# A change to a kernel

A Trainium2 kernel in raw Bass. Each change is traced through the code before it is run; then its result is given, and at the end why.

## The inputs

From the reference program:

~~~python
kernel_name = 'mk_hybrid_d2_jaxref_r8_6f8600'
~~~

The reference program's inputs, by name, type and shape:

~~~text
L0_attn_a_hidden_states: float32 [4, 512, 256]
L0_attn_a_W_qkv: float32 [256, 6144]
L0_attn_a_conv_w: float32 [6144, 1, 4]
L0_attn_a_W_z: float32 [256, 2048]
L0_attn_a_W_b: float32 [256, 16]
L0_attn_a_W_a: float32 [256, 16]
L0_attn_a_dt_bias: float32 [16]
L0_attn_a_A_log: float32 [16]
L0_attn_a_norm_weight: float32 [128]
L0_attn_a_W_out: float32 [2048, 256]
L0_attn_b_A_log: float32 [256, 16]
L0_attn_b_D: float32 [256]
L0_attn_b_W_x: float32 [96, 256]
L0_attn_b_W_dt: float32 [256, 64]
L0_attn_b_b_dt: float32 [256]
L0_ffn_router_w: float32 [256, 8]
L0_ffn_gate_w: float32 [8, 256, 256]
L0_ffn_up_w: float32 [8, 256, 256]
L0_ffn_down_w: float32 [8, 256, 256]
L0_ffn_shared_gate_w: float32 [256, 256]
L0_ffn_shared_up_w: float32 [256, 256]
L0_ffn_shared_down_w: float32 [256, 256]
L1_attn_a_global_tokens: float32 [1, 16, 256]
L1_attn_a_ln_scale: float32 [256]
L1_attn_a_ln_bias: float32 [256]
L1_attn_a_Wq: float32 [256, 256]
L1_attn_a_Wk: float32 [256, 256]
L1_attn_a_Wv: float32 [256, 256]
L1_attn_a_Wo: float32 [256, 256]
L1_attn_b_wq: float32 [256, 256]
L1_attn_b_wk: float32 [256, 256]
L1_attn_b_wv: float32 [256, 256]
L1_attn_b_wo: float32 [256, 256]
L1_attn_b_bo: float32 [256]
L1_ffn_gate_w: float32 [256, 32]
L1_ffn_w_gate: float32 [32, 256, 96]
L1_ffn_w_up: float32 [32, 256, 96]
L1_ffn_w_down: float32 [32, 96, 256]
~~~

## The kernel

This version passes the check below. Parts that the changes do not touch are left out, as marked.

~~~python
from collections import namedtuple
from contextlib import ExitStack, contextmanager
import concourse.bass as bass
from concourse import mybir
from concourse.alu_op_type import AluOpType as ALU
ACT = mybir.ActivationFunctionType
F32 = mybir.dt.float32
F32R = mybir.dt.float32r
BF16 = mybir.dt.bfloat16
U8 = mybir.dt.uint8
U32 = mybir.dt.uint32
AX_X = mybir.AxisListType.X
# ... lines 13 to 16 left out
P = 128
BATCH, SEQ, D = 4, 512, 256
TOKENS = BATCH * SEQ
TILES = TOKENS // P
BT = SEQ // P
KD = D // P
BANK = 512
NEG = -1.0e30
@contextmanager
def signals(nc, names):
    with ExitStack() as st:
        sems = {n: st.enter_context(nc.semaphore(n)) for n in names.split()}
        yield named(**sems)
        for s in sems.values():
            nc.sync.sem_clear(s)
        nc.all_engine_barrier()
# ... lines 33 to 39 left out
    def settle(self, n=None):
        if self.n:
            self.eng.wait_ge(self.sem, self.n if n is None else n)
def make_constants(nc, mem, sb):
    c = Constants()
    c.ident = sb("ident", [P, P], F32)
# ... lines 46 to 78 left out
def layer_norm(nc, sb_in, c, psum, src, normed, normed_t, scale_bias=None, parts=None, aside=None):
# ... lines 80 to 85 left out
        more, also = aside or ("", None)
        s = st.enter_context(signals(nc, "dve_step var_ready std_ready scales_ready even_ready odd_ready turned copied high_ready " + more))
        block = st.enter_context(nc.Block())
# ... lines 89 to 170 left out
def load_input(nc, c, x, zeros, src, slots):
    QB, G = 80, 16
# ... lines 173 to 175 left out
    with signals(nc, "loaded cleared zeroed pool_step") as s, nc.Block() as block:
# ... lines 177 to 180 left out
        def _(pool):
# ... lines 182 to 196 left out
            for j in range(7):
# ... lines 198 to 200 left out
                step(nc.gpsimd.affine_select(out=own, in_=own, compare_op=ALU.is_ge, fill=NEG, base=-G,
                                             pattern=[[-1, n]], channel_multiplier=1))
                step.settle()
                step(nc.gpsimd.affine_select(out=own, in_=own, compare_op=ALU.is_ge, fill=NEG, base=G + 31,
                                             pattern=[[1, n]], channel_multiplier=-1))
                step.settle()
                if j == 0:
                    step(nc.gpsimd.affine_select(out=own, in_=own, compare_op=ALU.is_ge, fill=NEG, base=-G - 31,
                                                 pattern=[[0, n]], channel_multiplier=1))
                    step.settle()
                step(nc.gpsimd.affine_select(out=own, in_=own, compare_op=ALU.is_ge, fill=NEG, base=P - 2,
                                             pattern=[[0, n]], channel_multiplier=-1))
                step.settle()
            step(nc.gpsimd.affine_select(out=mask_t[:, :], in_=mask_t[:, :], compare_op=ALU.is_ge, fill=0.0, base=-G,
                                         pattern=[[0, SEQ]], channel_multiplier=1))
# ... lines 216 to 240 left out
def experts_top1(nc, c, psum, x, normed, w, moved, turn):
    E, NB = 8, TOKENS // BANK
    SLOTS = TILES + E - 1
    EARLY = 3
    ALL = KD * 512 + 2 * D
    BY_POOL = 4
    I32 = mybir.dt.int32
    with ExitStack() as st:
        def sb(name, shape, dt):
            return st.enter_context(nc.sbuf_tensor(f"{name}{nc.next_id()}", shape, dt))
        tokens = [sb("tokens" + a, [P, KD, TOKENS], F32R) for a in "hl"]
        raw = sb("raw", [P, 2, ALL], F32)
        parts = [sb("experts" + a, [P, E + 1, ALL], F32R) for a in "hl"]
        router = sb("router", [P, KD, E], F32)
        router_p = sb("router_p", [P, KD, 2, E], F32R)
# ... lines 256 to 261 left out
        chosen_b = sb("chosen_b", [P, TILES, E], BF16)
# ... lines 263 to 274 left out
        product = sb("product", [P, BANK], F32)
# ... lines 276 to 283 left out
        def part(a, i):
# ... lines 285 to 306 left out
        layer_norm(nc, sb, c, psum, x, normed, None, parts=tokens,
                   aside=("router_in even_in odd_in pool_step", first_experts))
        with signals(nc, "even_in odd_in high_ready pool_low dve_low dve_step logits_ready max_ready exp_ready "
# ... lines 310 to 365 left out
            def _(pe):
# ... lines 367 to 375 left out
                def up(u):
# ... lines 377 to 379 left out
                    cols = slice(n * BANK, (n + 1) * BANK)
# ... lines 381 to 388 left out
                def down(n):
# ... lines 390 to 399 left out
                    mm.then_inc(s.down_ready, 1)
# ... lines 401 to 408 left out
                def counts():
                    pe.wait_ge(s.chosen_ready, 1)
# ... lines 411 to 420 left out
                    mm.then_inc(s.count_ready, 1)
                shared(0, EARLY, counts)
                pe.wait_ge(s.added, EARLY)
# ... lines 424 to 437 left out
                def chosen(a, j, lo, hi):
                    return parts[a][:, bass.ds(names_now[j], 1), lo:hi].rearrange("p a n -> p (a n)")
                def gate_up(j):
                    pe.wait_ge(s.x_ready, j + 1)
                    if j >= 2:
                        pe.wait_ge(s.product_ready, j - 1)
# ... lines 444 to 449 left out
                def turn_hidden(j):
                    pe.wait_ge(s.product_ready, j + 1)
# ... lines 452 to 482 left out
            def _(act):
                def high(i):
                    if i >= 2:
                        act.wait_ge(s.odd_in if i % 2 else s.even_in, 16 * (i // 2))
                    nc.scalar.activation(part(0, i), raw[:, i % 2, :], ACT.Copy).then_inc(s.high_ready, 1)
                def gated(u):
                    act.wait_ge(s.up_ready, u + 1)
                    if u >= 2:
                        act.wait_ge(s.hidden_ready, u - 1)
# ... lines 492 to 494 left out
                act.wait_ge(s.max_ready, 1)
                nc.scalar.activation(score[:, :], score[:, :], ACT.Exp, scale=-1.0).then_inc(s.exp_ready, 1)
# ... lines 497 to 514 left out
                for j in range(SLOTS + 2):
                    if j + 1 < SLOTS:
                        x_high(j + 1)
                    if j < SLOTS:
                        act.wait_ge(s.gate_up_ready, j + 1)
                        if j >= 2:
                            act.wait_ge(s.product_ready, j - 1)
                        nc.scalar.activation(silu[:, j % 2, 0:D], psum[:, j % 2, 0:D], ACT.Silu)\
                            .then_inc(s.silu_ready, 1)
# ... lines 524 to 539 left out
            def _(dve):
                step = Chain(dve, s.dve_step)
                dve.wait_ge(s.logits_ready, 1)
# ... lines 543 to 550 left out
                nc.vector.tensor_copy(score[:, :], top[:, :, 0]).then_inc(s.max_ready, 1)
# ... lines 552 to 556 left out
                nc.vector.tensor_tensor(chosen_b[:, :, :], names[:, None, :].to_broadcast([P, TILES, E]),
                                        index_f[:, :, None].to_broadcast([P, TILES, E]), ALU.is_equal)\
                    .then_inc(s.chosen_ready, 1)
                dve.wait_ge(s.exp_ready, 1)
# ... lines 561 to 567 left out
                dve.wait_ge(s.count_ready, 1)
                dve.wait_ge(s.chosen_ready, 1)
# ... lines 570 to 599 left out
                def hidden(u):
                    n, f = divmod(u, 2)
                    dve.wait_ge(s.gated, u + 1)
                    if n >= 1:
                        dve.wait_ge(s.down_ready, n)
                    if u >= 1:
                        dve.wait_ge(s.hidden_ready, u)
                    step(nc.vector.tensor_tensor(product[:, :], silu[:, u % 2, :], psum[:, 2 + u % 2, :], ALU.mult))
                    step.settle()
                    step(nc.vector.tensor_copy(work[0][:, f, :], product[:, :]))
                    step.settle()
                    nc.vector.tensor_tensor(work[1][:, f, :], product[:, :], work[0][:, f, :], ALU.subtract)\
                        .then_inc(s.hidden_ready, 1)
                def add(n):
                    dve.wait_ge(s.down_ready, n + 1)
                    for k in range(2):
                        xm = x[:, 4 * n + 2 * k:4 * n + 2 * k + 2, :].rearrange("p m d -> p (m d)")
                        ins = nc.vector.tensor_tensor(xm, psum[:, 4 + 2 * (n % 2) + k, :], xm, ALU.add)
                    ins.then_inc(s.added, 1)
                def low(i):
                    dve.wait_ge(s.high_ready, i)
                    nc.vector.tensor_tensor(part(1, i), raw[:, i % 2, :], part(0, i), ALU.subtract)\
                        .then_inc(s.dve_low, 1)
                for u in range(2 * EARLY):
# ... lines 624 to 626 left out
                    if u >= 2 and BY_POOL + u - 1 <= E:
                        low(BY_POOL + u - 1)
                add(EARLY - 1)
                for i in range(BY_POOL + 2 * EARLY - 1, E + 1):
                    low(i)
                def x_low(j):
                    dve.wait_ge(s.x_high, j + 1)
                    nc.vector.tensor_tensor(x_parts[1][:, j % 2, :], psum[:, 2 + j % 2, 0:D], x_parts[0][:, j % 2, :],
                                            ALU.subtract).then_inc(s.x_ready, 1)
                x_low(0)
                for j in range(SLOTS + 1):
                    if j + 1 < SLOTS:
                        x_low(j + 1)
                    if j < SLOTS:
                        dve.wait_ge(s.silu_ready, j + 1)
                        if j >= 2:
                            dve.wait_ge(s.h_turned, j - 1)
                        nc.vector.tensor_tensor(product[:, (j % 2) * D:(j % 2 + 1) * D], silu[:, j % 2, 0:D],
                                                psum[:, j % 2, D:2 * D], ALU.mult).then_inc(s.product_ready, 1)
                    if j >= 1:
                        k = j - 1
                        dve.wait_ge(s.h_high, k + 1)
                        nc.vector.tensor_tensor(h_parts[1][:, k % 2, :], psum[:, 4 + k % 2, 0:D],
                                                h_parts[0][:, k % 2, :], ALU.subtract).then_inc(s.h_ready, 1)
# ... lines 651 to 655 left out
                for g in range(4):
                    dve.wait_ge(back[g], 64 * (turn + 1))
                    if g >= EARLY:
                        dve.wait_ge(s.added, g + 1)
# ... lines 660 to 663 left out
def experts_top8(nc, c, psum, x, normed, w):
    E, I, NB = 32, 96, TOKENS // BANK
    TOP_K = 8
    CAPACITY = 2 * (TOKENS * TOP_K // E)
    GROUPS, PER = 4, 6
    GC = PER * P
    UNITS = GROUPS * NB * PER
    with ExitStack() as st:
        def sb(name, shape, dt):
            return st.enter_context(nc.sbuf_tensor(f"{name}{nc.next_id()}", shape, dt))
        router = sb("router", [P, KD, E], F32)
        router_p = sb("router_p", [P, KD, 2, E], F32R)
        negmax = sb("negmax", [P, TILES], F32)
        prob = sb("prob", [P, TILES, E], F32)
        logits = sb("logits", [P, TILES, E], F32)
        top = sb("top", [P, TILES, 8], F32)
        total = sb("total", [P, TILES], F32)
        rest = logits
# ... lines 682 to 688 stand in the diff
                                for name in ("gate", "up", "down"))
# ... lines 690 to 697 stand in the diff
                src = (w.gate, w.up)[k].rearrange("(q p) c -> p q c", p=P)[:, :, g * GC:(g + 1) * GC]
                to = raw[:, i % 2, :].rearrange("p (q c) -> p q c", q=KD)
            else:
                src = w.down.rearrange("(t p) c -> p t c", p=P)[:, g * PER:(g + 1) * PER, :]
                to = raw[:, i % 2, :].rearrange("p (t c) -> p t c", c=D)
            sp.dma_start(to, src).then_inc(sem, 16)
        def part_of(i):
            g, k = divmod(i, 3)
            return [t[:, g % 2, :] for t in (gate_p, up_p, down_p)[k]]
        def first_pieces(s, block):
            @block.sync
            def _(sp):
# ... lines 710 to 774 stand in the diff
                for m in range(TILES):
                    at = m % 8 * 2 * E
                    for t, n in ((0, 2 * E), (1, E)):
                        for q in range(KD):
                            mm = nc.tensor.matmul(psum[:, 4 + m // 8, at:at + n], tokens[t][:, q, m * P:(m + 1) * P],
                                                  router_p[:, q, 0:n // E, :].rearrange("p a e -> p (a e)"),
                                                  start=(t == 0 and q == 0), stop=(t == 1 and q == KD - 1),
                                                  skip_group_check=True)
# ... lines 783 to 790 stand in the diff
                    for part, bank in ((gate_p, u % 2), (up_p, 2 + u % 2)):
                        for i, (a, r) in enumerate(PARTS):
                            for q in range(KD):
                                mm = nc.tensor.matmul(psum[:, bank, :],
                                                      part[a][:, g % 2, q * GC + t * P:q * GC + (t + 1) * P],
# ... lines 796 to 811 stand in the diff
                    for k in range(4):
                        for i, (a, r) in enumerate(PARTS):
                            mm = nc.tensor.matmul(psum[:, 6 + k // 2, (k % 2) * D:(k % 2 + 1) * D],
                                                  hidden[a][:, u % 2, k * P:(k + 1) * P],
                                                  down_p[r][:, g % 2, t * D:(t + 1) * D],
                                                  start=(t == 0 and i == 0 and k % 2 == 0),
                                                  stop=(t == PER - 1 and i == 2), skip_group_check=True)
                    mm.then_inc(s.down_ready, 1)
                up(0)
                up(1)
                pe.wait_ge(s.chosen_ready, 1)
                nc.tensor.matmul(psum[:, 5, :], c.before_b[:, :], chosen_b[:, :, :].rearrange("p m e -> p (m e)"),
                                 start=True, stop=False, skip_group_check=True)
                for m in range(TILES - 1):
                    n = TILES - 1 - m
                    mm = nc.tensor.matmul(psum[:, 5, (m + 1) * E:].rearrange("p (n e) -> p n e", e=E),
# ... lines 828 to 845 stand in the diff
                act.wait_ge(s.max_ready, 1)
                nc.scalar.activation(prob[:, :, :], logits[:, :, :], ACT.Exp).then_inc(s.exp_ready, 1)
                def gate(u):
                    act.wait_ge(s.up_ready, u + 1)
                    if u >= 2:
                        act.wait_ge(s.product_ready, u - 1)
# ... lines 852 to 861 stand in the diff
            def _(dve):
                step = Chain(dve, s.dve_step)
                dve.wait_ge(s.logits_ready, 1)
                sides = psum[:, 4:6, :].rearrange("p b (m a e) -> p (b m) a e", a=2, e=E)
                step(nc.vector.tensor_copy(logits[:, :, :], sides[:, :, 1, :]))
                step.settle()
                step(nc.vector.tensor_tensor(logits[:, :, :], sides[:, :, 0, :], logits[:, :, :], ALU.add))
                step.settle()
                step(nc.vector.tensor_reduce(negmax[:, :], logits[:, :, :], AX_X, ALU.max))
                step.settle()
                nc.vector.tensor_tensor(logits[:, :, :], logits[:, :, :], negmax[:, :, None].to_broadcast([P, TILES, E]),
                                        ALU.subtract).then_inc(s.max_ready, 1)
                dve.wait_ge(s.exp_ready, 1)
                for m in range(TILES):
                    step(nc.vector.max(top[:, m, :], prob[:, m, :]))
                step.settle()
                step(nc.vector.tensor_reduce(total[:, :], top[:, :, :], AX_X, ALU.add))
                for m in range(TILES):
# ... lines 880 to 904 stand in the diff
                    if v >= NB:
                        dve.wait_ge(s.added, v - NB + 1)
                    for k in range(2):
                        xm = x[:, 4 * n + 2 * k:4 * n + 2 * k + 2, :].rearrange("p m d -> p (m d)")
                        ins = nc.vector.tensor_tensor(xm, psum[:, 6 + k, :], xm, ALU.add)
# ... lines 910 to 923 stand in the diff
                    nc.vector.tensor_tensor(hidden[1][:, u % 2, :], now, hidden[0][:, u % 2, :], ALU.subtract)\
                        .then_inc(s.hidden_ready, 1)
                    if u % PER == 0 and u > 0:
                        add(u // PER - 1)
                add(GROUPS * NB - 1)
def selective_scan(nc, c, psum, x, normed, w):
    N, R = 16, 64
    WIDE = KD * BANK
    UNITS = BATCH * N
    BY_POOL = 4
    with ExitStack() as st:
        def sb(name, shape, dt=F32):
            return st.enter_context(nc.sbuf_tensor(f"{name}{nc.next_id()}", shape, dt))
        normed_t = sb("normed_t", [P, KD, TOKENS])
        wx = sb("wx", [P, KD, P])
        wdt = sb("wdt", [R, D])
        a_log = sb("a_log", [P, KD, N])
        a_neg = sb("a_neg", [P, KD, N])
        d_col = sb("d_col", [P, KD])
        b_dt = sb("b_dt", [P, KD])
        pick = sb("pick", [P, 2 * N, P], F32R)
        both = sb("both", [P, 2, BANK], F32R)
# ... lines 946 to 957 left out
        def weights(s, block):
            @block.sync
            def _(sp):
                by_dim = w.x_t.rearrange("(k p) r -> p k r", p=P)
                sp.dma_start(wx[:, :, 0:R + 2 * N], by_dim).then_inc(s.loaded, 16)
                sp.dma_start(wx[:, :, R + 2 * N:P], by_dim[:, :, R:R + 2 * N]).then_inc(s.loaded, 16)
# ... lines 964 to 970 left out
            def _(pool):
                step = Chain(pool, s.pool_step)
                ones = drive[:, :, :].rearrange("p a i -> p (a i)")[:, 0:N * P].rearrange("p (n i) -> p n i", i=P)
                step(nc.gpsimd.memset(both[0:R, :, :].bitcast(F32), 0.0))
                step(nc.gpsimd.memset(decay[:, :, BANK:BANK + 1], 0.0))
                for part in range(2):
                    step(nc.gpsimd.memset(ones, 0.0))
                    for first in (R, R + 2 * N):
                        step.settle()
                        step(nc.gpsimd.affine_select(out=ones, in_=ones, compare_op=ALU.not_equal, fill=1.0,
                                                     base=-first - N * part, pattern=[[-1, N], [0, P]],
                                                     channel_multiplier=1))
                    step.settle()
                    step(nc.gpsimd.tensor_copy(pick[:, N * part:N * (part + 1), :], ones))
                    step.settle()
        layer_norm(nc, sb, c, psum, x, normed, normed_t, aside=("loaded pool_step", weights))
# ... lines 987 to 996 left out
        with signals(nc, "neg_ready xp_psum dt_ready high_ready both_ready pre_psum sides_ready exp_done log_done sum_ready "
# ... lines 998 to 1005 left out
            def _(pe):
                def project(b):
                    if b > 1:
                        pe.wait_ge(s.added, 2 * (b - 1))
# ... lines 1010 to 1021 left out
                def spread_b(g):
                    if g >= 1:
                        pe.wait_ge(s.b_out, g)
                    if g % N == 0:
                        pe.wait_ge(s.both_ready, g // N + 1)
# ... lines 1027 to 1033 left out
                def turn(b):
                    pe.wait_ge(s.y_ready, KD * (b + 1))
                    if b > 0:
                        pe.wait_ge(s.added, 2 * b)
# ... lines 1038 to 1072 left out
            def _(act):
                nc.scalar.activation(a_neg[:, :, :], a_log[:, :, :], ACT.Exp).then_inc(s.neg_ready, 1)
                act.wait_ge(s.neg_ready, 1)
                nc.scalar.activation(a_neg[:, :, :], a_neg[:, :, :], ACT.Copy, scale=-1.0).then_inc(s.neg_ready, 1)
                def split(b):
# ... lines 1078 to 1082 left out
                    nc.scalar.activation(dt_in[:, :], psum[0:R, y_bank(b, 0), :], ACT.Copy).then_inc(s.dt_ready, 1)
                def sides(b):
# ... lines 1085 to 1087 left out
                    for k in range(KD):
                        now = slice(k * BANK, (k + 1) * BANK)
                        nc.scalar.activation(mag[:, now], psum[:, y_bank(b, k), :], ACT.Abs, bias=b_dt[:, k:k + 1])
                        ins = nc.scalar.activation(above[:, now], psum[:, y_bank(b, k), :], ACT.Relu,
                                                   bias=b_dt[:, k:k + 1])
                    ins.then_inc(s.sides_ready, 1)
# ... lines 1094 to 1097 left out
                def b_out(g):
# ... lines 1099 to 1101 left out
                    nc.scalar.activation(b_row[:, g % 4, :], psum[:, 0, :], ACT.Copy).then_inc(s.b_out, 1)
                def c_out(g):
# ... lines 1104 to 1106 left out
                    nc.scalar.activation(c_row[:, :], psum[:, 1 + g % 2, :], ACT.Copy).then_inc(s.c_out, 1)
# ... lines 1108 to 1137 left out
            def _(pool):
                def steps_out(b):
                    pool.wait_ge(s.log_done, b + 1)
                    if b > 1:
                        pool.wait_ge(s.decay_ready, N * (b - 1))
                    nc.gpsimd.tensor_tensor(delta[:, b % 2, :], above[:, :], mag[:, :], ALU.add).then_inc(s.sum_ready, 1)
                    pool.wait_ge(s.sum_ready, b + 1)
                    if b > 1:
                        pool.wait_ge(s.drive_ready, N * (b - 1))
# ... lines 1147 to 1178 left out
            def _(dve):
                def rest(b):
                    dve.wait_ge(s.high_ready, b + 1)
                    nc.vector.tensor_tensor(both[R + 2 * N:P, b % 2, :], psum[R + 2 * N:P, y_bank(b, 0), :],
                                            both[R + 2 * N:P, b % 2, :], ALU.subtract).then_inc(s.both_ready, 1)
# ... lines 1184 to 1198 left out
                def y_out(b):
                    dve.wait_ge(s.summed, N * (b + 1))
# ... lines 1201 to 1226 left out
def attention(nc, c, psum, x, normed_t, w, windowed):
    H, DH, G, WINDOW = 16, 16, 16, 32
    HG = 4
    NG = H // HG
    side = WINDOW + G
    with ExitStack() as st:
        def sb(name, shape, dt):
            return st.enter_context(nc.sbuf_tensor(f"{name}{nc.next_id()}", shape, dt))
# ... lines 1235 to 1246 left out
        prob = sb("prob", [P, 2, HG, BANK], F32)
# ... lines 1248 to 1299 left out
        with nc.Fori(0, BATCH) as b:
            with signals(nc, "x_ready side_ready proj_psum proj_ready scored topped dve_step exped scaled "
# ... lines 1302 to 1319 left out
                def job_psum(n):
                    to, rows, cols, _, _ = jobs[n]
# ... lines 1322 to 1502 left out
    UNITS = BATCH * H
# ... lines 1504 to 1508 left out
        def sb(name, shape, dt=F32):
            return st.enter_context(nc.sbuf_tensor(f"{name}{nc.next_id()}", shape, dt))
# ... lines 1511 to 1549 left out
        layer_norm(nc, sb, c, psum, x, normed, None, parts=tokens,
                   aside=("q_in k_in v_in o_in bo_in pool_step", weights))
# ... lines 1552 to 1608 left out
                def spread(b, g):
                    if b > 0:
                        sp.wait_ge(s.turned_last, H * (b - 1) + 4 * g + 4)
                    sp.wait_ge(q_out[g // 2], 32 * (b + 1))
                    sp.wait_ge(k_out[g // 2], 32 * (b + 1))
                    for a in range(2):
                        for to, src in ((qs[:, a, :, :], w.stack_q), (ks[:, :, :], w.stack_k)):
                            rows = src[g // 2, :, :, :]
                            rows = bass.AP(tensor=rows.tensor, offset=rows.offset + (64 * a + 2 * (g % 2)) * BANK,
                                           ap=[[4 * BANK, DH], [P * BANK, 4], [1, 2 * BANK]])
                            sp.dma_start(to[64 * a:64 * a + 64, 2 * g:2 * g + 2, :].rearrange("p j n -> p (j n)")
                                         .bitcast(F32), rows).then_inc(group_in[g], 16)
# ... lines 1621 to 1924 left out
        def sb(name, shape):
            return st.enter_context(nc.sbuf_tensor(f"{name}{nc.next_id()}", shape, F32))
# ... lines 1927 to 1935 left out
        more, also = aside
        s = st.enter_context(signals(nc, "dve_step var_ready std_ready var2_ready std2_ready scales_ready even_ready odd_ready shift_ready "
                                         "turned full_ready high_ready low_ready scale_in " + more))
        block = st.enter_context(nc.Block())
# ... lines 1940 to 2015 left out
def attention_window(nc, c, psum, x, normed, w):
    H, DH, G, PAIRS = 16, 16, 16, 8
    QB, NB = 80, 7
# ... lines 2019 to 2023 left out
    UNITS = BATCH * H
# ... lines 2025 to 2029 left out
        def sb(name, shape, dt=F32):
            return st.enter_context(nc.sbuf_tensor(f"{name}{nc.next_id()}", shape, dt))
# ... lines 2032 to 2165 left out
                def spread(b, g):
                    if b > 0:
                        sp.wait_ge(s.turned_s, H * (b - 1) + 4 * g + 4)
                    sp.wait_ge(q_out[g // 2], 32 * (b + 1))
                    sp.wait_ge(k_out[g // 2], 48 * (b + 1))
                    for a in range(2):
                        for to, src, row in ((qs[:, a, 2 * g:2 * g + 2, :].rearrange("p j n -> p (j n)"), w.stack_q, QW),
                                             (ks[:, 2 * g:2 * g + 2, :, :].rearrange("p j b n -> p (j b n)"), w.stack_k,
                                              NB * P)):
                            rows = src[g // 2]
                            rows = bass.AP(tensor=rows.tensor, offset=rows.offset + (64 * a + 2 * (g % 2)) * row,
                                           ap=[[4 * row, DH], [P * row, 4], [1, 2 * row]])
                            sp.dma_start(to[64 * a:64 * a + 64, :].bitcast(F32), rows).then_inc(group_in[g], 16)
# ... lines 2179 to 2463 left out
def gated_delta(nc, c, psum, x, normed, w):
    H, DK, TAPS = 16, 128, 4
    LEVELS = (4, 5, 6)
    SMALL = 16
# ... lines 2468 to 2473 left out
    with ExitStack() as st:
        def sb(name, shape, dt):
            return st.enter_context(nc.sbuf_tensor(name, shape, dt))
# ... lines 2477 to 2686 left out
        UNITS = 3 * BATCH
# ... lines 2688 to 2730 left out
        with signals(nc, NAMES) as s, nc.Block() as block:
# ... lines 2732 to 3085 left out
            def _(act):
# ... lines 3087 to 3113 left out
                for h in HEADS:
# ... lines 3115 to 3128 left out
                    for g in CH:
                        for b in range(BATCH):
                            m = b * BT + g
                            ins = nc.scalar.activation(decay[:, g, b, :], log_rows[:, b, g * P:(g + 1) * P],
# ... lines 3133 to 3138 left out
                    nc.scalar.activation(packed(corners, 2), quarter(lower, 2), ACT.Copy).then_inc(s.corners_ready, 1)
                    for g in CH:
                        act.wait_ge(s.k_turned, NCHUNK * h + g + 1)
                        for b in range(BATCH):
                            ins = nc.scalar.activation(k_end[:, g, b, :], psum[:, 2 * g, b * P:(b + 1) * P], ACT.Copy,
                                                       scale=column(to_end[:, :], g)[:, b:b + 1])
                        ins.then_inc(s.k_ready, 1)
# ... lines 3146 to 3150 left out
                    nc.scalar.activation(quarter(inv_t, 2), packed(swapped, 2), ACT.Copy).then_inc(s.side_block, 1)
                    if h + 1 < H:
                        last_tap(h + 1, 0)
                    for n in range(len(LEVELS)):
                        rows = rows_of(n)
                        for j in range(2):
# ... lines 3157 to 3161 left out
                            nc.scalar.activation(halves[0:rows, 2 * j:2 * j + 2, :, :]
                                                 .rearrange("p g b i -> p (g b i)"), psum[0:rows, 2 * j, :], ACT.Copy).then_inc(s.half_ready, 1)
# ... lines 3164 to 3190 left out
            def _(dve):
                step = Chain(dve, s.dve_step)
                def other_taps(h, u):
                    dve.wait_ge(s.tap_done, UNITS * h + u + 1)
                    for back in range(1, TAPS):
                        ins = nc.vector.scalar_tensor_tensor(
# ... lines 3197 to 3202 left out
                    ins.then_inc(s.conv_done, 1)
# ... lines 3204 to 3216 left out
                def add_out(h, i):
                    ch, j = divmod(i, 2)
                    dve.wait_ge(s.out_psum, FILLS * h + i + 1)
                    for e in range(2):
                        b = 2 * j + e
                        xm = x[:, b * BT + ch, :]
                        ins = nc.vector.scalar_tensor_tensor(
                            out=xm, in0=psum[:, fill_bank(h, i), e * D:(e + 1) * D],
                            scalar=factor[:, ch, b:b + 1], in1=xm, op0=ALU.mult, op1=ALU.add)
                    ins.then_inc(s.added, 1)
                for u in range(UNITS):
                    other_taps(0, u)
                for h in HEADS:
# ... lines 3230 to 3295 left out
                    for j in range(1, SMALL - 1):
                        n = SMALL - 1 - j
                        part = partial[:, 0:j * n].rearrange("p (c i) -> p c i", c=j)
# ... lines 3299 to 3305 left out
                    spread = corners.rearrange("p (i k c) -> p i k c", i=SMALL, k=2)
# ... lines 3307 to 3371 left out
                    for ch in CH:
# ... lines 3373 to 3378 left out
                        for b in range(BATCH):
                            m = b * BT + ch
                            ins = nc.vector.scalar_tensor_tensor(out=right[:, b, :], in0=psum[:, 0, b * P:(b + 1) * P],
                                                                 scalar=old_gate[:, m:m + 1], in1=v_norm[:, ch, b, :],
                                                                 op0=ALU.mult, op1=ALU.add)
                        ins.then_inc(s.right_ready, 1)
# ... lines 3385 to 3404 left out
def program(nc, w, out, stages="gemfawcw"):
    with ExitStack() as st:
        def sb(name, shape, dt):
            return st.enter_context(nc.sbuf_tensor(name, shape, dt))
        psum = st.enter_context(nc.psum_tensor("psum", [P, 8, BANK], F32))
# ... lines 3410 to 3416 left out
        load_input(nc, c, x, normed, w["L0_attn_a_hidden_states"], w["L0_ffn_slots_in"])
        def group(prefix, **names):
            return named(**{k: w[prefix + v] for k, v in names.items()})
        delta_w = group("L0_attn_a_", w_qkv="W_qkv", conv_w="conv_w", w_z="W_z", w_b="W_b", w_a="W_a",
                        dt_bias="dt_bias", a_log="A_log", norm="norm_weight", w_out="W_out", rows="rows")
        scan_w = group("L0_attn_b_", a_log="A_log", d="D", x_t="W_x_t", dt_t="W_dt_t", b_dt="b_dt")
        top1_w = group("L0_ffn_", router="router_w", experts="experts", shared="shared", slots_in="slots_in",
                       slots_out="slots_out")
# ... lines 3425 to 3431 stand in the diff
                continue
            if stage in "ef":
                experts_top1(nc, c, psum, x, normed, top1_w, moved, routed)
                routed += 1
                continue
            if stage == "m":
                selective_scan(nc, c, psum, x, normed, scan_w)
                continue
# ... lines 3440 to 3452 left out
def kernel(**inputs):
# ... lines 3454 to 3457 left out
    arrays, tensors = {}, {}
    pairs = [inputs["L0_ffn_" + n] for n in ("gate_w", "up_w", "down_w")]
    alone = [inputs["L0_ffn_shared_" + n] for n in ("gate_w", "up_w", "down_w")]
    def packed(gate, up, down):
        sides = np.concatenate([np.asarray(gate), np.asarray(up)], axis=-1)
        e = sides.shape[0]
        sides = sides.reshape(e, KD, P, 2 * D).transpose(0, 2, 1, 3).reshape(e, P, -1)
        low = np.asarray(down).reshape(e, 2, P, D).transpose(0, 2, 1, 3).reshape(e, P, -1)
        return np.concatenate([sides, low], axis=-1)
# ... lines 3467 to 3469 left out
    for name, a in inputs.items():
# ... lines 3471 to 3480 left out
            a = a.reshape(-1, D)
        a = np.ascontiguousarray(a)
        arrays[name] = a
        tensors[name] = nc.dram_tensor(name, a.shape, mybir.dt.from_np(a.dtype), kind="ExternalInput").ap()
    for name in ("L0_ffn_slots_in", "L0_ffn_slots_out"):
        tensors[name] = nc.dram_tensor(name, ((TILES + 7) * P, D), F32).ap()
    for name, shape in (("stack_q", (2, 4, P, BANK)), ("stack_k", (2, 4, P, BANK))):
        tensors["L1_attn_b_" + name] = nc.dram_tensor("L1_attn_b_" + name, shape, F32).ap()
# ... lines 3489 to 3494 stand in the diff
    return r.results[0]["out"]
~~~

## The check

Each version is built for the chip and then run in the instruction-level simulator with its race detector on. The run must end, and the outputs must be finite and agree with the reference within bounds. A version can fail by a data race, a semaphore race, a deadlock, NaN or inf, wrong values, a read of memory that it has not written, or a refusal by the build. The simulator fills memory that was never written with NaN and refuses most reads of bytes that still belong to an earlier tile. The race detector takes semaphore waits and drains, with what follows from them, as order. Queue order serves between TensorE's matmuls and transposes, except in the row-tile case below; on another engine it does not order a compute instruction's write after an earlier compute instruction's read, whatever the distance. It also counts as data races, when nothing orders them, two engines on one PSUM bank and 32-partition quadrant, reads included; two matmuls from different row tiles of one tiling mode into one bank and quadrant; and two Pool instructions in which different Q7 cores both read or both write the same 16 partitions, the cores being counted from each operand's start partition. A wait on an engine's compute instruction covers its earlier compute instructions. Most reads of SBUF or PSUM bytes last written under another tensor's name are refused, padding included.

## Change 1, to the kernel above

~~~diff
--- before.py
+++ after.py
@@ -682,7 +682,6 @@
         chosen = sb("chosen", [P, TILES, E], F32)
         chosen_b = sb("chosen_b", [P, TILES, E], BF16)
         weight = sb("weight", [P, TILES, E], F32)
-        weight_two = sb("weight_two", [P, TILES, 2, E], F32)
         raw = sb("raw", [P, 2, KD * GC], F32)
         tokens = [sb("tokens" + a, [P, KD, TOKENS], F32R) for a in "hl"]
         gate_p, up_p, down_p = ([sb(name + a, [P, 2, KD * GC], F32R) for a in "hl"]
@@ -690,8 +689,9 @@
         hidden = [sb("hidden" + a, [P, 2, BANK], F32R) for a in "hl"]
         product = sb("product", [P, 2, BANK], F32)
         silu = sb("silu", [P, 2, BANK], F32)
-        row_of = sb("row_of", [P, E * I], F32R)
-        weight_t = sb("weight_t", [P, TOKENS], F32R)
+        weight_t = sb("weight_t", [E, TOKENS], F32)
+        RING = 4
+        rows = sb("rows", [P, RING, BANK], F32)
         def load_piece(sp, i, sem):
             g, k = divmod(i, 3)
             if k < 2:
@@ -710,65 +710,67 @@
                 sp.dma_start(router[:, :, :], w.router.rearrange("(k p) e -> p k e", p=P)).then_inc(s.router_in, 16)
                 load_piece(sp, 0, s.even_in)
                 load_piece(sp, 1, s.odd_in)
-                sp.wait_ge(s.rows_step, 16)
-                sp.dma_start(row_of[E:2 * E, :].bitcast(F32), row_of[0:E, :].bitcast(F32)).then_inc(s.rows_copied, 16)
-                sp.wait_ge(s.rows_copied, 16)
+                sp.wait_ge(s.even_in, 16)
+                sp.wait_ge(s.odd_in, 16)
             @block.gpsimd
             def _(pool):
                 pool.wait_ge(s.router_in, 16)
                 step = Chain(pool, s.rows_step)
-                step(nc.gpsimd.memset(row_of[:, :].bitcast(F32), 0.0))
-                step(nc.gpsimd.memset(weight_t[:, :].bitcast(F32), 0.0))
                 step(nc.gpsimd.tensor_copy(router_p[:, :, 0, :], router[:, :, :]))
-                rows = product[0:E, :, :].rearrange("p a n -> p (a n)")
-                N = 2 * BANK
-                for r in range(3):
-                    step(nc.gpsimd.memset(rows, 1.0))
-                    step.settle()
-                    step(nc.gpsimd.affine_select(out=rows, in_=rows, compare_op=ALU.is_ge, fill=0.0, base=r * N,
-                                                 pattern=[[1, N]], channel_multiplier=-I))
-                    step.settle()
-                    step(nc.gpsimd.affine_select(out=rows, in_=rows, compare_op=ALU.is_ge, fill=0.0,
-                                                 base=I - 1 - r * N, pattern=[[-1, N]], channel_multiplier=I))
-                    step.settle()
-                    ins = nc.gpsimd.tensor_copy(row_of[0:E, r * N:(r + 1) * N], rows)
-                    if r == 0:
-                        step(nc.gpsimd.tensor_tensor(router_p[:, :, 1, :], router[:, :, :], router_p[:, :, 0, :],
-                                                     ALU.subtract))
-                    step(ins)
-                    step.settle()
-                for i in range(2):
-                    high, low = part_of(i)
-                    pool.wait_ge((s.even_in, s.odd_in)[i], 16)
-                    nc.gpsimd.tensor_copy(high, raw[:, i, :]).then_inc(s.piece_high, 1)
-                    pool.wait_ge(s.piece_high, i + 1)
-                    nc.gpsimd.tensor_tensor(low, raw[:, i, :], high, ALU.subtract)
+                step.settle()
+                step(nc.gpsimd.tensor_tensor(router_p[:, :, 1, :], router[:, :, :], router_p[:, :, 0, :], ALU.subtract))
+                step.settle()
         layer_norm(nc, sb, c, psum, x, normed, None, parts=tokens,
-                   aside=("router_in even_in odd_in piece_high rows_step rows_copied", first_pieces))
+                   aside=("router_in even_in odd_in rows_step", first_pieces))
         def unit(u):
             v, t = divmod(u, PER)
             g, n = divmod(v, NB)
             return v, g, n, t
-        with signals(nc, "even_in odd_in piece_high piece_ready dve_step logits_ready max_ready exp_ready "
-                         "chosen_ready count_ready weight_ready weight_turned weight_high weight_split up_ready "
-                         "silu_ready spread product_ready hidden_ready down_ready added") as s, nc.Block() as block:
+        with signals(nc, "even_in odd_in rows_out rows0 rows1 rows2 rows3 piece_high piece_ready dve_step logits_ready max_ready exp_ready "
+                         "picked chosen_ready count_ready weight_ready weight_turned weight_copied up_ready "
+                         "silu_ready product_ready hidden_ready down_ready added") as s, nc.Block() as block:
+            rows_in = (s.rows0, s.rows1, s.rows2, s.rows3)
             @block.sync
             def _(sp):
-                for i in range(2, 3 * GROUPS):
-                    if i >= 4:
-                        sp.wait_ge(s.piece_ready, i - 3)
+                def piece(i):
+                    sp.wait_ge(s.piece_ready, i - 1)
                     load_piece(sp, i, (s.even_in, s.odd_in)[i % 2])
+                def weight_rows(u):
+                    v, g, n, t = unit(u)
+                    first, inside = divmod((g * PER + t) * P, I)
+                    part = min(I - inside, P)
+                    if u >= RING:
+                        sp.wait_ge(s.product_ready, u - RING + 1)
+                    cols = slice(n * BANK, (n + 1) * BANK)
+                    sp.dma_start(rows[0:part, u % RING, :], w.rows[first, cols].partition_broadcast(part))\
+                        .then_inc(rows_in[u % RING], 16)
+                    sp.dma_start(rows[part:P, u % RING, :], w.rows[first + 1, cols].partition_broadcast(P - part))\
+                        .then_inc(rows_in[u % RING], 16)
+                for i in range(2, 6):
+                    piece(i)
+                sp.wait_ge(s.weight_copied, 4)
+                sp.dma_start(w.rows, weight_t[:, :]).then_inc(s.rows_out, 16)
+                sp.wait_ge(s.rows_out, 16)
+                for u in range(UNITS):
+                    weight_rows(u)
+                    v, g, n, t = unit(u)
+                    if g + 2 < GROUPS and n == 1 and t == 0:
+                        piece(3 * (g + 2))
+                        piece(3 * (g + 2) + 1)
+                    if 0 < g < GROUPS - 1 and n == 0 and t == PER - 1:
+                        piece(3 * (g + 1) + 2)
                 sp.wait_ge(s.even_in, 16 * (3 * GROUPS // 2 - 1))
                 sp.wait_ge(s.odd_in, 16 * (3 * GROUPS // 2 - 1))
             @block.gpsimd
             def _(pool):
-                for i in range(2, 3 * GROUPS):
+                for i in range(3 * GROUPS):
                     high, low = part_of(i)
-                    pool.wait_ge((s.even_in, s.odd_in)[i % 2], 16 * (i // 2))
+                    if i >= 2:
+                        pool.wait_ge((s.even_in, s.odd_in)[i % 2], 16 * (i // 2))
                     if i // 3 >= 2:
                         pool.wait_ge(s.down_ready, NB * PER * (i // 3 - 1))
                     nc.gpsimd.tensor_copy(high, raw[:, i % 2, :]).then_inc(s.piece_high, 1)
-                    pool.wait_ge(s.piece_high, i - 1)
+                    pool.wait_ge(s.piece_high, i + 1)
                     nc.gpsimd.tensor_tensor(low, raw[:, i % 2, :], high, ALU.subtract).then_inc(s.piece_ready, 1)
             @block.tensor
             def _(pe):
@@ -783,8 +785,8 @@
                 mm.then_inc(s.logits_ready, 1)
                 def up(u):
                     v, g, n, t = unit(u)
-                    if t == 0 and n == 0 and g > 0:
-                        pe.wait_ge(s.piece_ready, 3 * g)
+                    if t == 0 and n == 0:
+                        pe.wait_ge(s.piece_ready, 3 * g + 2)
                     if u >= 2:
                         pe.wait_ge(s.product_ready, u - 1)
                     cols = slice(n * BANK, (n + 1) * BANK)
@@ -796,16 +798,10 @@
                                                       tokens[r][:, q, cols], start=(i == 0 and q == 0),
                                                       stop=(i == 2 and q == KD - 1))
                     mm.then_inc(s.up_ready, 1)
-                def spread(u):
-                    v, g, n, t = unit(u)
-                    if u == 0:
-                        pe.wait_ge(s.weight_split, 4)
-                    nc.tensor.matmul(psum[:, 4 + u % 2, :], row_of[:, (g * PER + t) * P:(g * PER + t + 1) * P],
-                                     weight_t[:, n * BANK:(n + 1) * BANK], start=True, stop=True).then_inc(s.spread, 1)
                 def down(u):
                     v, g, n, t = unit(u)
                     if t == 0 and n == 0:
-                        pe.wait_ge(s.piece_ready, 3 * g + 1)
+                        pe.wait_ge(s.piece_ready, 3 * g + 3)
                     pe.wait_ge(s.hidden_ready, u + 1)
                     if t == 0 and v >= 1:
                         pe.wait_ge(s.added, v)
@@ -828,18 +824,15 @@
                                           c.ones_b[:, :], chosen_b[:, m:m + 1, :].to_broadcast([P, n, E]),
                                           start=False, stop=(m == TILES - 2), skip_group_check=True)
                 mm.then_inc(s.count_ready, 1)
-                pe.wait_ge(s.weight_ready, 2)
+                pe.wait_ge(s.weight_ready, 1)
                 for j in range(4):
                     for t in range(4):
-                        both = weight_two[:, 4 * j + t, :, :].rearrange("p a e -> p (a e)")
-                        mm = nc.tensor.transpose(psum[0:2 * E, 4 + j, t * P:(t + 1) * P], both, c.ident[:, :])
+                        mm = nc.tensor.transpose(psum[0:E, 4 + j, t * P:(t + 1) * P], weight[:, 4 * j + t, :],
+                                                 c.ident[:, :])
                     mm.then_inc(s.weight_turned, 1)
-                spread(0)
-                spread(1)
                 for u in range(1, UNITS + 1):
                     if 2 <= u < UNITS:
                         up(u)
-                        spread(u)
                     down(u - 1)
             @block.scalar
             def _(act):
@@ -852,10 +845,12 @@
                     nc.scalar.activation(silu[:, u % 2, :], psum[:, u % 2, :], ACT.Silu).then_inc(s.silu_ready, 1)
                 gate(0)
                 gate(1)
+                act.wait_ge(s.picked, 1)
+                nc.scalar.activation(chosen_b[:, :, :], chosen[:, :, :], ACT.Copy).then_inc(s.chosen_ready, 1)
                 for j in range(4):
                     act.wait_ge(s.weight_turned, j + 1)
-                    nc.scalar.activation(weight_t[0:2 * E, j * BANK:(j + 1) * BANK], psum[0:2 * E, 4 + j, :], ACT.Copy)\
-                        .then_inc(s.weight_high, 1)
+                    nc.scalar.activation(weight_t[:, j * BANK:(j + 1) * BANK], psum[0:E, 4 + j, :], ACT.Copy)\
+                        .then_inc(s.weight_copied, 1)
                 for u in range(2, UNITS):
                     gate(u)
             @block.vector
@@ -880,25 +875,17 @@
                     step(nc.vector.match_replace(rest[:, m, :], top[:, m, :], prob[:, m, :], -1.0))
                 step.settle()
                 step(nc.vector.reciprocal(total[:, :], total[:, :]))
-                step(nc.vector.tensor_scalar(chosen[:, :, :], rest[:, :, :], 0.0, None, ALU.is_lt))
-                step.settle()
-                nc.vector.tensor_copy(chosen_b[:, :, :], chosen[:, :, :]).then_inc(s.chosen_ready, 1)
-                step(nc.vector.tensor_tensor(weight[:, :, :], prob[:, :, :], chosen[:, :, :], ALU.mult))
+                nc.vector.tensor_scalar(chosen[:, :, :], rest[:, :, :], 0.0, None, ALU.is_lt).then_inc(s.picked, 1)
+                step(nc.vector.scalar_tensor_tensor(out=weight[:, :, :], in0=rest[:, :, :], scalar=0.0, in1=prob[:, :, :],
+                                                    op0=ALU.is_lt, op1=ALU.mult))
                 step.settle()
                 step(nc.vector.tensor_tensor(weight[:, :, :], weight[:, :, :],
                                              total[:, :, None].to_broadcast([P, TILES, E]), ALU.mult))
                 step.settle()
                 dve.wait_ge(s.count_ready, 1)
-                for a in range(2):
-                    nc.vector.scalar_tensor_tensor(
-                        out=weight_two[:, :, a, :], in0=psum[:, 5, :].rearrange("p (m e) -> p m e", e=E),
-                        scalar=float(CAPACITY), in1=weight[:, :, :], op0=ALU.is_lt, op1=ALU.mult)\
-                        .then_inc(s.weight_ready, 1)
-                for j in range(4):
-                    low = weight_t[E:2 * E, j * BANK:(j + 1) * BANK]
-                    dve.wait_ge(s.weight_high, j + 1)
-                    nc.vector.tensor_tensor(low, psum[E:2 * E, 4 + j, :], low, ALU.subtract)\
-                        .then_inc(s.weight_split, 1)
+                nc.vector.scalar_tensor_tensor(
+                    out=weight[:, :, :], in0=psum[:, 5, :].rearrange("p (m e) -> p m e", e=E),
+                    scalar=float(CAPACITY), in1=weight[:, :, :], op0=ALU.is_lt, op1=ALU.mult).then_inc(s.weight_ready, 1)
                 def add(v):
                     n = v % NB
                     dve.wait_ge(s.down_ready, PER * (v + 1))
@@ -910,14 +897,14 @@
                     ins.then_inc(s.added, 1)
                 for u in range(UNITS):
                     dve.wait_ge(s.silu_ready, u + 1)
-                    dve.wait_ge(s.spread, u + 1)
                     if u >= 2:
                         dve.wait_ge(s.hidden_ready, u - 1)
                         dve.wait_ge(s.down_ready, u - 1)
                     now = product[:, u % 2, :]
                     step(nc.vector.tensor_tensor(now, silu[:, u % 2, :], psum[:, 2 + u % 2, :], ALU.mult))
                     step.settle()
-                    nc.vector.tensor_tensor(now, now, psum[:, 4 + u % 2, :], ALU.mult).then_inc(s.product_ready, 1)
+                    dve.wait_ge(rows_in[u % RING], 32 * (u // RING + 1))
+                    nc.vector.tensor_tensor(now, now, rows[:, u % RING, :], ALU.mult).then_inc(s.product_ready, 1)
                     dve.wait_ge(s.product_ready, u + 1)
                     step(nc.vector.tensor_copy(hidden[0][:, u % 2, :], now))
                     step.settle()
@@ -3425,7 +3412,7 @@
         window_w = group("L1_attn_a_", stack_q="stack_q", stack_k="stack_k", global_t="global_tokens_t", ln_scale="ln_scale", ln_bias="ln_bias",
                          q_t="Wq_t", k_t="Wk_t", v_t="Wv_t", o_t="Wo_t")
         causal_w = group("L1_attn_b_", stack_q="stack_q", stack_k="stack_k", q_t="wq_t", k_t="wk_t", v_t="wv_t", o_t="wo_t", bo="bo")
-        top8_w = group("L1_ffn_", router="gate_w", gate="w_gate", up="w_up", down="w_down")
+        top8_w = group("L1_ffn_", router="gate_w", gate="w_gate", up="w_up", down="w_down", rows="rows")
         for stage in stages:
             if stage == "w":
                 experts_top8(nc, c, psum, x, normed, top8_w)
@@ -3489,6 +3476,7 @@
     for name, shape in (("stack_q", (2, 4, P, 560)), ("stack_k", (2, 4, P, 7, P))):
         tensors["L1_attn_a_" + name] = nc.dram_tensor("L1_attn_a_" + name, shape, F32).ap()
     tensors["L0_attn_a_rows"] = nc.dram_tensor("L0_attn_a_rows", (2, 16, TOKENS), F32).ap()
+    tensors["L1_ffn_rows"] = nc.dram_tensor("L1_ffn_rows", (32, TOKENS), F32).ap()
     out = nc.dram_tensor("out", (BATCH, SEQ, D), F32, kind="ExternalOutput").ap()
     program(nc, tensors, out)
     r = run_bass_kernel_spmd(nc, [arrays], core_ids=[0])
~~~

### Trace

1. The diff, in order.
- Buffers: `weight_two` and `row_of` go. `weight_t` becomes [32, 2048] F32. `rows` [128, 4, 512] F32 is new.
- First block: SP waits `even_in` and `odd_in` at 16. Pool builds only `router_p`. Pieces 0 and 1 are no longer split there.
- Signals: `rows_out`, `rows0`..`rows3`, `picked` and `weight_copied` are added. `spread`, `weight_high` and `weight_split` go.
- SP: pieces 2..11 interleave with a DRAM store of weights and 96 pairs of broadcast loads.
- Pool: splits pieces 0..11.
- PE: new `piece_ready` thresholds, no `spread`, transposes of 32 columns into banks 4..7.
- ACT: writes `chosen_b`, copies `psum[0:E, 4 + j, :]` to `weight_t`.
- DVE: one weight product into `weight`, and a gate multiply from `rows`.
- Program: DRAM tensor `L1_ffn_rows` (32, 2048) and the group field `rows`.

2. Space: per partition `weight_two` gave up 4096 bytes and `row_of` 12288, `weight_t` stays at 8192, and `rows` adds 8192. The net is 8192 bytes less. The second block names 25 semaphores.

3. First block. Does anything read `raw` before its load? SP waits both semaphores at 16, then `signals` clears them and runs `nc.all_engine_barrier()`. Pool reads `raw[:, 0, :]` and `raw[:, 1, :]` in the next block, hence after landing. `router_p` half 0 is written, `step.settle()`, then half 1 is formed from it, then settled. That gap matters on Pool, and it is waited.

4. Pool counts. For i=0: copy, `piece_high` 1, `pool.wait_ge(s.piece_high, i + 1)` = 1, subtract, `piece_ready` 1. For i=2 the wait is `even_in` 16, which piece 2 raises in the fresh semaphore. For i=6 it is 48 (pieces 2, 4, 6), and for i=11 it is `odd_in` 80 (3, 5, 7, 9, 11). SP's final waits are 16*(6-1)=80 each, which agree. Reload of a slot: `sp.wait_ge(s.piece_ready, i - 1)`; piece 2 needs 1, so piece 0 has been fully split. Each load on one parity follows consumption of its predecessor, so no two DMAs mix on `even_in` or `odd_in`.

5. Can SP, now carrying two streams, deadlock? Pieces 2..5 need `piece_ready` 1..4, and Pool takes i<6 without `down_ready`. Then SP waits `weight_copied` 4, which depends on PE, ACT and DVE.
- PE: logits, `up(0)` at `piece_ready` 2, `up(1)`, then `chosen_ready`.
- ACT: `Exp`, `gate(0)`, `gate(1)`, `picked`, then `chosen_ready`.
- DVE raises `picked` needing only `exp_ready`.
- PE counts, DVE raises `weight_ready` 1, PE transposes, ACT copies four times. Nothing here needs SP beyond pieces 0 and 1.

6. Trips of the u loop. At u=6 (g=0, n=1, t=0), pieces 6 and 7 need `piece_ready` 5 and 6, both reachable freely. At u=29 (g=1, n=0, t=5), piece 8 needs 7: Pool must split piece 6, after `down_ready` 24. Rows through unit 29 are already issued. `up(24)` needs 5 and `down(24)` needs 6, both present, so down 0..23 completes without SP. At u=30, piece 9 needs 8 and piece 10 needs 9. Piece 8's split again asks only `down_ready` 24. At u=53 (g=2, n=0, t=5), piece 11 needs 10, piece 9's split, after `down_ready` 48. `up(48)` asks 8, available from the 24 stage. `up(72)` asks 11 and `down(72)` asks 12; piece 11 was issued at 53. Every piece 0..11 appears once, and no cycle arises.

7. Is a half of the split weights overwritten while PE reads it? Piece 6 goes to `g % 2` = 0 after 24 downs. PE issued `up(23)` before `down(22)`, and matmuls complete in program order per the Trainium skill's TensorE page. That covers the group 0 reads.

8. DRAM round trip. SP waits `weight_copied` 4, stores, waits `rows_out` 16, then loads. The DMA page of the Trainium skill demands exactly such a completion wait, because a shared queue does not order the two transfers. All 32 rows and four 512-column blocks are written. A second stage "w" reuses the tensor: the first call's last loads are waited by DVE through `rows_in`, followed by the barrier, so the new store is ordered after them.

9. Index range. Tile 0: first=0, inside=0, part=96, then 32 from row 1. Tile 1: start 128, first=1, inside=32, part=64, then 64. Tile 2: start 256, first=2, inside=64, part=32, then 96. Tile 23: start 2944, first=30, part=32, then 96 from row 31, in bounds. The pattern repeats every 384, so each tile holds exactly two experts and all 128 partitions are loaded. Column ranges follow n, as `tokens` does.

10. Ring. For u=4 the load waits `product_ready` 1, raised by the multiply that read slot 0. DVE waits `32 * (u // RING + 1)`: 32 for u=0, 64 for u=4, 768 for u=95 (24 uses of `rows3`). Two DMAs share a semaphore, but only their full sum is waited, and the next pair starts after that sum was observed. No partial count can satisfy it.

11. The removed `weight_split` wait protected something: `spread(0)` held PE until banks 4..7 were read. Does `down(0)` now overwrite bank 6 or 7 while ACT copies it? `down(0)` waits `hidden_ready` 1. That follows DVE's wait on `rows0` 32, which follows `rows_out`, which follows `weight_copied` 4. ACT has finished. `up(2)` uses banks 0 and 2 only, after `product_ready` 1, so it stays clear.

12. Other PSUM use. The count writes bank 5 after `chosen_ready`; this follows `picked`, hence the logit reads. DVE reads bank 5 after `count_ready`; the transposes into 4 and 5 follow `weight_ready` 1. One raised level suffices because a single instruction now produces the weights. ACT reads bank 4+j after `weight_turned` j+1 while PE writes a different bank. DVE no longer reads these banks.

13. DVE formulas. `rest` holds -1 where selected, so `is_lt` 0 then times `prob` equals the old `chosen` product. `match_replace` was settled before it. The reciprocal and this step are settled before the multiply by `total`, which is settled before the in-place capacity product. That product takes one PSUM and one SBUF input, legal. `chosen` goes to ACT through `picked` and is not rewritten. `now` times `rows` has both SBUF inputs starting at partition 0, after `step.settle()`.

14. Shapes and numerics. The transpose of [128, 32] F32 gives [32, 128], matching `psum[0:E, ...]`. ACT writes F32, DMAs do not cast, and `w.rows[first, cols].partition_broadcast(part)` yields [part, 512]. No printed line elsewhere shows this helper. The weights stay in fp32 instead of a two-part split, so precision is not lost. `silu` and `product` reuse still rests on `product_ready` and `hidden_ready`.

15. No fault was found. The riskiest new access is PE's overwrite of banks 6 and 7 after the loss of `weight_split`, closed by `pe.wait_ge(s.hidden_ready, u + 1)` through `dve.wait_ge(rows_in[u % RING], ...)` and `sp.wait_ge(s.weight_copied, 4)`. Next is SP's interleaving, closed by the counts of step 6. The forecast is a pass.

Verdict before the run: it passes the check (chance of passing: 91 in 100).

### Result

The version passed the check. It also gave the right result on a Trainium2 chip.

## Why change 1 passed

A near version failed with a semaphore race:

~~~text
SemaphoreRace: DVE (I-34106) waits for semaphore $105 rows_in >= 32, which can be met by SP (I-30779) (incremented it to 16), SP (I-30780) (incremented it to 32) and also by SP (I-30784) (incremented it to 96), SP (I-30785) (incremented it to 112): on hardware the wait may pass after either.
~~~

From that version to this one:

~~~diff
--- before.py
+++ after.py
@@ -727,7 +727,8 @@
             g, n = divmod(v, NB)
             return v, g, n, t
-        with signals(nc, "even_in odd_in rows_out rows_in piece_high piece_ready dve_step logits_ready max_ready exp_ready "
+        with signals(nc, "even_in odd_in rows_out rows0 rows1 rows2 rows3 piece_high piece_ready dve_step logits_ready max_ready exp_ready "
                          "picked chosen_ready count_ready weight_ready weight_turned weight_copied up_ready "
                          "silu_ready product_ready hidden_ready down_ready added") as s, nc.Block() as block:
+            rows_in = (s.rows0, s.rows1, s.rows2, s.rows3)
             @block.sync
             def _(sp):
@@ -743,7 +744,7 @@
                     cols = slice(n * BANK, (n + 1) * BANK)
                     sp.dma_start(rows[0:part, u % RING, :], w.rows[first, cols].partition_broadcast(part))\
-                        .then_inc(s.rows_in, 16)
+                        .then_inc(rows_in[u % RING], 16)
                     sp.dma_start(rows[part:P, u % RING, :], w.rows[first + 1, cols].partition_broadcast(P - part))\
-                        .then_inc(s.rows_in, 16)
+                        .then_inc(rows_in[u % RING], 16)
                 for i in range(2, 6):
                     piece(i)
@@ -903,5 +904,5 @@
                     step(nc.vector.tensor_tensor(now, silu[:, u % 2, :], psum[:, 2 + u % 2, :], ALU.mult))
                     step.settle()
-                    dve.wait_ge(s.rows_in, 32 * (u + 1))
+                    dve.wait_ge(rows_in[u % RING], 32 * (u // RING + 1))
                     nc.vector.tensor_tensor(now, now, rows[:, u % RING, :], ALU.mult).then_inc(s.product_ready, 1)
                     dve.wait_ge(s.product_ready, u + 1)
~~~

The most fragile place is the ring of broadcast loads. SP may run four units ahead: `sp.wait_ge(s.product_ready, u - RING + 1)` starts only at u=4, so the pairs for u=0 to 3 can all be in flight together.

In the near version all of them raised one `rows_in`, and DVE waited `32 * (u + 1)`. The message names exactly this. A wait for 32 can be met by SP (I-30779) and SP (I-30780), but also by SP (I-30784) and SP (I-30785) of later loads. The Trainium skill's DMA page gives the rule: two DMAs in flight on one semaphore can fill each other's count, so each in-flight slot needs its own.

Here `.then_inc(rows_in[u % RING], 16)` gives every slot its own semaphore, and DVE waits `32 * (u // RING + 1)`. For u=0 that is 32 on `rows0`. The next pair on `rows0`, for u=4, waits `product_ready` 1, which DVE raises only after passing that wait. The two loads of one pair do share a semaphore, but the wait asks for their full sum, so their completion order is irrelevant. At u=95 the wait is 768 on `rows3`, all 24 pairs.

The DRAM round trip is ordered by `sp.wait_ge(s.rows_out, 16)`.

The trace in hindsight. The forecast was right. Step 10 decided it: per-slot semaphores, full sum waited, next pair issued only after that. Step 15 ranked the PSUM overwrite of step 11 as riskiest instead, but the near run broke on the ring counts that step 10 had closed.

Step 12 is false where it says "DVE no longer reads these banks". Of banks 4 to 7, DVE still reads 4 and 5 for the logits, 5 in the capacity product and 6 and 7 in `add`; its reads of the transposed weights and of the `spread` results in banks 4 and 5 went. The logit reads are ordered by `logits_ready` and, through `picked`, `chosen_ready`, the capacity product by `count_ready` and `weight_ready`, and `add` by `down_ready` and `added`.

Step 14 left `partition_broadcast` open, since its definition is not printed. The build, the simulator pass and the right result on the chip settle that use.

To carry over. When a change streams DMA loads through a ring, check that each slot in flight has its own semaphore, that the wait asks for the full sum of that slot's loads, and that the slot's next load is issued only after the slot's last read, with its increments ordered after that wait or after the increments that the wait counted.
